# A change to a kernel

A Trainium2 kernel in raw Bass. Each change is traced through the code before it is run; then its result is given, and at the end why.

## The inputs

From the reference program:

~~~python
kernel_name = 'mk_decoder_postln_d1_seqx_r4_565eb8'
~~~

The reference program's inputs, by name, type and shape:

~~~text
x: float32 [8, 512, 256]
ctx_1024: float32 [8, 512, 256]
L0_attn_Wq: float32 [256, 256]
L0_attn_bq: float32 [256]
L0_attn_Wk: float32 [256, 64]
L0_attn_bk: float32 [64]
L0_attn_Wv: float32 [256, 64]
L0_attn_bv: float32 [64]
L0_attn_Wo: float32 [256, 256]
L0_attn_bo: float32 [256]
L0_xattn_W_Q: float32 [16, 256, 64]
L0_xattn_W_K: float32 [16, 256, 64]
L0_xattn_W_V: float32 [16, 256, 64]
L0_xattn_W_O: float32 [16, 64, 256]
L0_xattn_b_Q: float32 [16, 64]
L0_xattn_b_K: float32 [16, 64]
L0_xattn_b_V: float32 [16, 64]
L0_xattn_b_O: float32 [256]
L0_ffn_gate_w: float32 [256, 64]
L0_ffn_shared_gate_w: float32 [256, 1]
L0_ffn_shared_gate_up_w: float32 [256, 1024]
L0_ffn_shared_down_w: float32 [512, 256]
L0_ffn_expert_gate_up_w: float32 [64, 256, 256]
L0_ffn_expert_down_w: float32 [64, 128, 256]
~~~

## The kernel

This version passes the check below. Parts that the changes do not touch are left out, as marked.

~~~python
from contextlib import ExitStack
import concourse.bass as bass
from concourse import mybir
F32 = mybir.dt.float32
F32R = mybir.dt.float32r
BF16 = mybir.dt.bfloat16
U32 = mybir.dt.uint32
ALU = mybir.AluOpType
ACT = mybir.ActivationFunctionType
AX_X = mybir.AxisListType.X
P = 128
B, SEQ, D = 8, 512, 256
TOK = B * SEQ
NT = SEQ // P
DC = D // P
H = 16
UNITS = H // 2
HD1, KV1 = 16, 4
HD2 = 64
STEPS = UNITS * NT
E, TOPK, CAP = 64, 8, 128
FS = 512
FI = 128
ROW = D + E
# ... lines 25 to 31 left out
TURNS = E // EU
def self_attention_timeline():
    pairs = [(g, i) for g in range(KV1) for i in range(2 * NT)]
# ... lines 35 to 42 stand in the diff
        if x + AHEAD < len(pairs):
            order.append(("M", pairs[x + AHEAD]))
            if pairs[x + AHEAD][1] == 2 * NT - 1:
                later.append((x + 2, ("NT", pairs[x + AHEAD][0])))
        order.append(("X", (g, i)))
        for due in [d for d in later if d[0] <= x]:
            order.append(due[1])
            later.remove(due)
        if i % 2 == 1:
# ... lines 52 to 58 stand in the diff
    for n in range(STEPS + 3):
        score = [("S2", n)] if n < STEPS else []
        transposes = [("T2", n - 2)] if 0 <= n - 2 < STEPS else []
# ... lines 62 to 68 stand in the diff
        if n < STEPS and n % 2 == 0:
            order.append(("pick", n // 2))
# ... lines 71 to 83 stand in the diff
        "SM": ["sm"], "RS": ["rs"],
        "o1": ["o1"], "x1T": ["x1T"], "Q2": ["q2"], "K2": ["k2"], "PV2": ["PV2"], "o2": ["o2"], "x2T": ["x2T"],
        "gate": ["gate"], "keys": ["keys"], "down": ["down"]}
# ... lines 87 to 103 stand in the diff
            return stack.enter_context(nc.sbuf_tensor(name, shape, dt))
        def psum(name, shape, dt=F32):
            return stack.enter_context(nc.psum_tensor(name, shape, dt))
        def sem(name):
            return stack.enter_context(nc.semaphore(name))
        q_parts = nc.dram_tensor("q_parts", (2, H * HD1, SEQ), F32).ap()
# ... lines 110 to 118 left out
        wq1 = sb("wq1", [P, DC, H * HD1])
        wk1 = sb("wk1", [P, DC, KV1 * HD1])
        wv1 = sb("wv1", [P, DC, KV1 * HD1])
        wo1 = sb("wo1", [P, KV1, D])
        wq2 = sb("wq2", [P, DC, H * HD2])
        wk2 = sb("wk2", [P, DC, H * HD2])
        wv2 = sb("wv2", [P, DC, H * HD2])
        wo2 = sb("wo2", [P, UNITS, D])
        gw = sb("gw", [P, DC, E + 1])
        supw = sb("supw", [P, DC, 2 * FS])
        sdownw = sb("sdownw", [P, FS // P, D])
        bq1c = sb("bq1c", [P, DC])
        bk1c = sb("bk1c", [KV1 * HD1, 1])
        bv1r = sb("bv1r", [P, KV1 * HD1])
        bqc = sb("bqc", [P, UNITS])
        bkc = sb("bkc", [P, UNITS])
        bvc = sb("bvc", [P, UNITS])
        bo1r = sb("bo1r", [P, D])
        bo2r = sb("bo2r", [P, D])
# ... lines 138 to 140 left out
        xs = sb("xs", [P, NT, D])
        cs = sb("cs", [P, NT, D])
        xT = sb("xT", [P, DC, SEQ])
        cT = sb("cT", [P, DC, SEQ])
        x1s = sb("x1s", [P, NT, D])
        x2s = sb("x2s", [P, NT, ROW])
        parts = sb("parts", [P, 2, 2, SEQ], F32R)
        k1parts = sb("k1parts", [KV1 * HD1, 2, SEQ], F32R)
        q1st = sb("q1st", [P, 4, SEQ], F32R)
        k1st = sb("k1st", [P, KV1, SEQ], F32R)
        k2z = sb("k2z", [P, 2, 2, 2, SEQ], F32R)
        q_slots = [q1st[:, :, :], parts[:, :, :, :].rearrange("p a b n -> p (a b) n"),
                   k2z[:, 0, :, :, :].rearrange("p a b n -> p (a b) n")]
        KQ = 4 * HD1 + 1
        v1s = sb("v1s", [P, NT, KV1, 32])
        v2s = sb("v2s", [P, NT, H * HD2])
        negmax1 = sb("negmax1", [P, 2, 4, NT])
        negrow = sb("negrow", [4 * NT, P], F32R)
# ... lines 159 to 161 left out
        pT = sb("pT", [P, 2, 2, NT, SEQ])
# ... lines 163 to 177 left out
        keyv = probs[:, 1, 1, 0:NT * E].rearrange("p (t h e) -> p t h e", t=2, h=2)
        top8 = sb("top8", [P, NT, TOPK])
        gtmp = sb("gtmp", [P, NT, 4])
# ... lines 181 to 189 stand in the diff
        idx = sb("idx", [P, E], U32)
# ... lines 191 to 198 left out
        yo = xT[:, :, :].rearrange("p c (b n) -> p (c b) n", b=2)
        fin = [xs[:], x1s[:]]
# ... lines 201 to 207 stand in the diff
        consts = sem("consts")
        id_zero = sem("id_zero")
        ones_done = sem("ones_done")
        wprep = sem("wprep")
        g_ready = sem("g_ready")
        g_done = [sem("g_done0"), sem("g_done1")]
        hi_done = sem("hi_done")
        base1 = sem("base1")
        base2 = sem("base2")
        parts_out = sem("parts_out")
        kparts_out = sem("kparts_out")
        k1_in = sem("k1_in")
        q1_in = [sem(f"q1_in{i}") for i in range(3)]
        nm_in = [sem(f"nm_in{i}") for i in range(3)]
# ... lines 222 to 233 left out
        res_done = sem("res_done")
# ... lines 235 to 249 left out
        batch_out = sem("batch_out")
# ... lines 251 to 267 left out
        e_yo = sem("e_yo")
# ... lines 269 to 280 stand in the diff
            return g_done[g_index[use, n] % 2]
        def s_written(eng, b, kind, n):
            eng.wait_ge(s_ready, b * NS + s_index[kind, n] + 1)
        def s_landed(eng, b, *steps):
            need = {}
# ... lines 286 to 288 left out
            for k, count in sorted(need.items()):
                eng.wait_ge(s_done[k], 1 + b * (NS // 2) + count)
# ... lines 291 to 294 left out
        def alone(eng):
# ... lines 296 to 301 stand in the diff
        def turn(eng, copy, b, n):
            u, qt = n // NT, n % NT
            nk = qt + 1
            eng.wait_ge(t_ready, step_no(b, n) + 1)
            if u >= 2:
                g_written(eng, b, "PV2", u - 2)
            copy(pT[:, u % 2, :, 0:nk, qt * P:(qt + 1) * P],
                 T[:, :, 0:nk * P].rearrange("p j (k n) -> p j k n", k=nk)).then_inc(pt_ready, 1)
# ... lines 310 to 380 stand in the diff
                    if not first_turn:
# ... lines 382 to 388 stand in the diff
                sp.dma_start(both[:, half * CAP:(half + 1) * CAP], found[half * E:(half + 1) * E, :]).then_inc(moved, 16)
            with sp.Fori(1, TURNS) as r:
                weights(r)
            for s in range(EU):
                sp.wait_ge(y_add[s], 16 * TURNS)
# ... lines 394 to 413 left out
        def _(pool):
# ... lines 415 to 430 left out
            nc.gpsimd.iota(token_key[:], pattern=[[-P, NT]], base=TOK, channel_multiplier=-1,
                           allow_small_or_imprecise_dtypes=True).then_inc(consts, 1)
            nc.gpsimd.iota(slot_no[:], pattern=[[0, 1]], base=0, channel_multiplier=1,
                           allow_small_or_imprecise_dtypes=True).then_inc(consts, 1)
            pool.wait_ge(id_zero, 2)
            nc.gpsimd.affine_select(out=ident[:], in_=ident[:], compare_op=ALU.not_equal, fill=1.0, base=0,
                                    pattern=[[-1, P]], channel_multiplier=1).then_inc(consts, 1)
            nc.gpsimd.affine_select(out=maskb[:], in_=maskb[:], compare_op=ALU.is_ge, fill=MASKED, base=0,
# ... lines 439 to 455 stand in the diff
                nc.gpsimd.tensor_scalar(varps[:], mv[:, :, 1], EPS, None, ALU.add).then_inc(ve_done, 1)
                pool.wait_ge(ve_done, k + 1)
                nc.gpsimd.tensor_tensor(rstd[:], varps[:], minus_half[:], ALU.pow).then_inc(rs_done, 1)
            with pool.Fori(0, B) as b:
                for kind, n in order:
                    if kind == "ln1":
                        inverse_deviation(2 * b)
# ... lines 463 to 471 stand in the diff
                                                ALU.add).then_inc(base2, 1)
                    elif kind == "keys":
                        pool.wait_ge(keyv_done, 1 + b + 1)
                        pool.dma_start(table[bass.ds(b * SEQ, SEQ), :].rearrange("(t p) n -> p t n", p=P), x2s[:]).then_inc(table_out, 16)
# ... lines 476 to 505 left out
            with pool.Fori(0, B) as b:
                inverse_deviation(2 * B + b)
        @block.tensor
# ... lines 509 to 523 stand in the diff
                for t in range(NT):
                    i = nc.tensor.transpose(dst[:, t * P:(t + 1) * P], src[:, t, c * P:(c + 1) * P], ident[:])
                i.then_inc(g_ready, 1)
            def product(dst, lhs, rhs):
                n = len(lhs)
                for i, (a, m) in enumerate(zip(lhs, rhs)):
                    last = nc.tensor.matmul(dst, a, m, start=(i == 0), stop=(i == n - 1))
                return last
            def scores(b, kind, n):
# ... lines 533 to 561 stand in the diff
                        if n == (0, 0):
                            pe.wait_ge(k1_in, 64 * (b + 1))
                        if i == 0:
                            pe.wait_ge(q1_in[g % 3], 80 * (b * (2 if g % 3 == 0 else 1) + g // 3 + 1))
# ... lines 566 to 584 left out
                    elif kind == "PV1":
                        g, kt = n
# ... lines 587 to 594 stand in the diff
                        if kt == NT - 1:
                            at.then_inc(z_ready, 1)
                    elif kind == "SM":
                        pe.wait_ge(z_copied, b * KV1 + n + 1)
# ... lines 599 to 602 left out
                    elif kind == "RS":
# ... lines 604 to 608 left out
                        at.then_inc(g_ready, 1)
# ... lines 610 to 615 stand in the diff
                            dst = bank(b, "o2", n, *(("PV2", u) for u in range(UNITS)))
# ... lines 617 to 620 left out
                        i.then_inc(g_ready, 1)
                    elif kind == "x1T":
# ... lines 623 to 632 stand in the diff
                        w = (qt + 1) * P
                        if qt == 0:
                            g_landed(pe, b, "q2", u)
# ... lines 636 to 639 left out
                        for j in range(2):
                            dst = bank2[:, j, 0:w]
                            hi = parts[:, u % 2, 0, qt * P:(qt + 1) * P]
# ... lines 643 to 656 left out
                    elif kind == "PV2":
# ... lines 658 to 665 left out
                        i.then_inc(g_ready, 1)
                    elif kind == "x2T":
# ... lines 668 to 673 stand in the diff
                                        [gw[:, c, :] for c in range(DC)])
                        i.then_inc(g_ready, 1)
# ... lines 676 to 734 left out
        def _(a):
            def evac(b, use, n, dst, bias=None):
                g_written(a, b, use, n)
                if bias is None:
                    nc.scalar.copy(dst, g_bank(use, n)).then_inc(g_sem(use, n), 1)
                else:
                    nc.scalar.activation(dst, g_bank(use, n), ACT.Identity, bias=bias).then_inc(g_sem(use, n), 1)
            def softmax(b, n):
# ... lines 743 to 746 left out
                for j in range(2):
# ... lines 748 to 773 stand in the diff
                        nc.scalar.activation(parts[:, n % 2, 0, :], g_bank("q2", n), ACT.Identity, bias=bqc[:, n:n + 1]).then_inc(hi_done, 1)
                    elif kind == "K2":
                        g_written(a, b, "k2", n)
# ... lines 777 to 779 left out
                        i.then_inc(hi_done, 1)
                    elif kind == "NT":
                        g_written(a, b, "nt", n)
                        if n >= 1:
                            a.wait_ge(nm_in[(n - 1) % 3], 16 * (b * (2 if (n - 1) % 3 == 0 else 1) + (n - 1) // 3 + 1))
                        nc.scalar.copy(negrow[:], g_bank("nt", n)[0:4 * NT, 0:P]).then_inc(g_sem("nt", n), 1)
# ... lines 786 to 791 stand in the diff
                        nc.scalar.copy(zT[:, n, :], T[:, n % 2, :]).then_inc(z_copied, 1)
# ... lines 793 to 798 left out
                    elif kind == "gate":
                        a.wait_ge(gmax_done, b + 1)
                        for t in range(NT):
                            nc.scalar.activation(gexp[:, t, :], g_bank("gate", 0)[:, t * (E + 1):t * (E + 1) + E], ACT.Exp,
                                                 bias=gneg[:, t:t + 1], accum_out=gsum[:, t:t + 1])
# ... lines 804 to 818 left out
            def experts(r, first_turn=False):
                for s in range(EU):
# ... lines 821 to 823 left out
                    nc.scalar.copy(xgT[:, s % PU, :], S[:, s % PU // 2, s % 2, 0:D]).then_inc(e_trs, 1)
# ... lines 825 to 827 left out
            with a.Fori(1, TURNS) as r:
                experts(r)
# ... lines 830 to 839 stand in the diff
                nc.vector.tensor_reduce(negmax[:, n % 4, :], s_slot("S2", n)[:, :, 0:w], AX_X, ALU.max, negate=True).then_inc(nm_ready, 1)
            def divide(b, n):
# ... lines 842 to 844 left out
                v.wait_ge(rr_ready, step_no(b, n) + 1)
# ... lines 846 to 859 stand in the diff
                                            ALU.subtract, ALU.mult).then_inc(ln_done, 1)
            def search(src, dst, r, at):
# ... lines 862 to 864 left out
                nc.vector.max(dst[:, 8 * r:8 * r + 8], src).then_inc(pick, 1)
                v.wait_ge(pick, at + 2 * r + 1)
                alone(v)
                nc.vector.match_replace(src, dst[:, 8 * r:8 * r + 8], src, 0.0).then_inc(pick, 1)
            nc.vector.memset(q1st[:].bitcast(F32), 0.0).then_inc(ones_done, 1)
            nc.vector.memset(parts[:].bitcast(F32), 0.0).then_inc(ones_done, 1)
            nc.vector.memset(k1st[KQ - 1:, :, :].bitcast(F32), 0.0).then_inc(ones_done, 1)
# ... lines 872 to 892 stand in the diff
                            nc.vector.tensor_copy(v2s[:, n // 2, 512:1024], g_bank("V2", n)).then_inc(g_sem("V2", n), 1)
# ... lines 894 to 905 stand in the diff
                            v.wait_ge(kept, 1 + b)
# ... lines 907 to 932 left out
                    elif kind in ("o1", "o2"):
                        tile = x1s if kind == "o1" else x2s
                        if n == 0:
                            v.wait_ge(*((base1, 1 + b + 1) if kind == "o1" else (base2, b + 1)))
                        g_written(v, b, kind, n)
                        dst = tile[:, 2 * n:2 * n + 2, 0:D]
# ... lines 939 to 948 stand in the diff
                        nc.vector.tensor_reduce(gneg[:], logits, AX_X, ALU.max, negate=True).then_inc(gmax_done, 1)
                        g_landed(v, b, "gate", 0)
# ... lines 951 to 1045 left out
            with v.Fori(0, B // 2) as k:
                for half in range(2):
                    v.wait_ge(f_in[half], 32 * (k + 1))
                    for t in range(2):
# ... lines 1050 to 1056 stand in the diff
        "L0_ffn_shared_gate_up_w", "L0_ffn_shared_down_w", "L0_ffn_expert_gate_up_w", "L0_ffn_expert_down_w"]
def kernel(**inputs):
# ... lines 1059 to 1064 left out
    for name in _INS:
        a = _np.ascontiguousarray(inputs[name])
        arrays[f"in_{name}_dram"] = a
        args.append(nc.dram_tensor(f"in_{name}_dram", a.shape, _mybir.dt.from_np(a.dtype), kind="ExternalInput").ap())
# ... lines 1069 to 1072 left out
~~~

## The check

Each version is built for the chip and then run in the instruction-level simulator with its race detector on. The run must end, and the outputs must be finite and agree with the reference within bounds. A version can fail by a data race, a semaphore race, a deadlock, NaN or inf, wrong values, a read of memory that it has not written, or a refusal by the build. The simulator fills memory that was never written with NaN and refuses most reads of bytes that still belong to an earlier tile. The race detector takes semaphore waits and drains, with what follows from them, as order. Queue order serves between TensorE's matmuls and transposes, except in the row-tile case below; on another engine it does not order a compute instruction's write after an earlier compute instruction's read, whatever the distance. It also counts as data races, when nothing orders them, two engines on one PSUM bank and 32-partition quadrant, reads included; two matmuls from different row tiles of one tiling mode into one bank and quadrant; and two Pool instructions in which different Q7 cores both read or both write the same 16 partitions, the cores being counted from each operand's start partition. A wait on an engine's compute instruction covers its earlier compute instructions. Most reads of SBUF or PSUM bytes last written under another tensor's name are refused, padding included.

## Change 1, to the kernel above

~~~diff
--- before.py
+++ after.py
@@ -35,8 +35,8 @@
     order, later = [], []
     for m in range(AHEAD):
         order.append(("M", pairs[m]))
-        if m % 3 == 0:
-            order.append(("V2", 1 + m // 3))
+        if m % 3 == 1:
+            order.append(("V2", m // 3))
         if m == 2 * NT:
             order.append(("NT", 0))
     for x, (g, i) in enumerate(pairs):
@@ -52,7 +52,7 @@
             later.append((x + 1, ("PV1", (g, i // 2))))
         if i == 2 * NT - 1:
             later += [(x + 2, ("E1", g)), (x + 3, ("SM", g)), (x + 5, ("RS", g))]
-    order += [("PV1", (KV1 - 1, NT - 1)), ("E1", KV1 - 1), ("V2", 5), ("SM", KV1 - 1), ("V2", 6), ("RS", KV1 - 1)]
+    order += [("PV1", (KV1 - 1, NT - 1)), ("E1", KV1 - 1), ("V2", 4), ("SM", KV1 - 1), ("V2", 5), ("RS", KV1 - 1)]
     return order
 def cross_attention_timeline(engine):
     order = [("Q2", 0)]
@@ -62,7 +62,7 @@
         division = [("R2", n - 1)] if 0 <= n - 1 < STEPS else []
         order += transposes + score if engine == "scalar" else score + division + transposes
         if n < STEPS and n // NT + 1 < UNITS:
-            if n % NT == 1:
+            if n % NT == 1 and n // NT >= 1:
                 order.append(("K2", n // NT + 1))
             if n % NT == 2:
                 order.append(("Q2", n // NT + 1))
@@ -71,13 +71,18 @@
         if n >= 3 and (n - 3) % NT == NT - 1:
             order.append(("PV2", (n - 3) // NT))
     return order
+def head_timeline():
+    return ([("xT", c) for c in range(DC)] + [("q1", c) for c in range(DC)] + [("k1", 0), ("v1", 0)] +
+            [("cT", c) for c in range(DC)])
 def batch_timeline(engine):
-    t = [("xT", c) for c in range(DC)] + [("q1", c) for c in range(DC)] + [("k1", 0), ("v1", 0)]
-    t += [("cT", c) for c in range(DC)] + [("V2", 0)]
-    t += self_attention_timeline()
-    t += [("o1", i) for i in range(2)] + [("V2", 7), ("K2", 0), ("ln1", 0)] + [("x1T", c) for c in range(DC)]
-    t += cross_attention_timeline(engine)
-    t += [("o2", i) for i in range(2)] + [("ln2", 0)] + [("x2T", c) for c in range(DC)]
+    t = self_attention_timeline()
+    fill = [("V2", 6), ("V2", 7), ("K2", 0), ("K2", 1)]
+    ln1 = [("ln1", 0), ("norm1", 0)]
+    t += [("o1", i) for i in range(2)] + (ln1 + fill if engine == "vector" else fill + ln1)
+    t += [("x1T", c) for c in range(DC)] + cross_attention_timeline(engine)
+    t += [("o2", i) for i in range(2)] + [("ln2", 0)]
+    head = head_timeline()
+    t += head[:3] + [("norm2", 0)] + head[3:] + [("x2T", c) for c in range(DC)]
     t += [("gate", 0), ("up", 0), ("up", 1), ("keys", 0), ("up", 2), ("up", 3)] + [("down", i) for i in range(2)]
     return t
 USES = {"xT": ["xT"], "q1": ["q1"], "k1": ["k1"], "v1": ["v1"], "cT": ["cT"], "V2": ["V2"], "NT": ["nt"],
@@ -87,17 +92,26 @@
 def build(nc, x, ctx, Wq1, bq1, Wk1, bk1, Wv1, bv1, Wo1, bo1, WQ, WK, WV, WO, bQ, bK, bV, bO,
           gate_w, sgate_w, sup_w, sdown_w, eup_w, edown_w, out):
     order = batch_timeline("tensor")
+    head = head_timeline()
+    g_first = {}
+    for kind, n in head:
+        for use in USES[kind]:
+            g_first[use, n] = len(g_first)
+    G0 = len(g_first)
     g_index = {}
     for kind, n in order:
         for use in USES.get(kind, []):
             g_index[use, n] = len(g_index)
     NG = len(g_index)
-    assert NG % 2 == 0
+    assert NG % 2 == 0 and G0 % 2 == 0 and all((g_first[use] - g_index[use]) % 2 == 0 for use in g_first)
     s_index = {}
     for kind, n in order:
         if kind in ("M", "X", "S2", "up"):
             s_index[kind, n] = len(s_index)
     NS = len(s_index)
+    HI_PARTS = ("q1", "k1", "K2", "Q2")
+    hi_first = {event: i for i, event in enumerate([event for event in head if event[0] in HI_PARTS])}
+    hi_index = {event: i for i, event in enumerate([event for event in batch_timeline("scalar") if event[0] in HI_PARTS])}
     assert NS % 2 == 0
     with ExitStack() as stack:
         def sb(name, shape, dt=F32):
@@ -181,9 +195,9 @@
         sig = sb("sig", [P, NT])
         keys = sb("keys", [P, CAP + SEQ // 2])
         found = sb("found", [P, CAP])
-        hid = v2s[:, 0:2, :].rearrange("p a (b n) -> p (a b) n", b=2)
-        tnh = v2s[:, 2, :].rearrange("p (s n) -> p s n", s=2)
-        y0s = v2s[:, 3, :].rearrange("p (t n) -> p t n", t=NT)
+        hid = pT[:, 0, 0, :, :]
+        tnh = pT[:, 0, 1, 0:2, :]
+        y0s = pT[:, 0, 1, 2:4, :].rearrange("p a (b n) -> p (a b) n", b=2)
         both = pT[0:E, 0, 1, 1, 0:2 * CAP]
         first = pT[0:E, 0, 1, 2, 0:CAP]
         idxf = pT[:, 0, 1, 3, 0:2 * E].rearrange("p (a e) -> p a e", a=2)
@@ -201,7 +215,10 @@
         fin1 = [cs[:], x2s[:, :, 0:D]]
         zero = sb("zero", [P, SEQ])
         zero_row = zero[0:1, :].rearrange("p (o n) -> p o n", o=1).to_broadcast([1, 4, SEQ])
-        w_in = sem("w_in")
+        w_head = sem("w_head")
+        w_values = sem("w_values")
+        w_cross = sem("w_cross")
+        w_ffn = sem("w_ffn")
         passed = sem("passed")
         x_in = sem("x_in")
         c_in = sem("c_in")
@@ -269,12 +286,18 @@
         y_add = [sem(f"y_add{i}") for i in range(EU)]
         f_in = [sem(f"f_in{i}") for i in range(2)]
         f_out = [sem(f"f_out{i}") for i in range(2)]
-        NW = 26
+        FIRST = None
+        def g_uses(b, use, n):
+            return g_first[use, n] + 1 if b is FIRST else G0 + b * NG + g_index[use, n] + 1
+        def g_done_count(b, k):
+            return 1 + k // 2 + 1 if b is FIRST else 1 + (G0 // 2) + b * (NG // 2) + k // 2 + 1
         def g_written(eng, b, use, n):
-            eng.wait_ge(g_ready, b * NG + g_index[use, n] + 1)
+            eng.wait_ge(g_ready, g_uses(b, use, n))
+        def head_no(b):
+            return 0 if b is FIRST else b + 1
         def g_landed(eng, b, use, n):
-            g = g_index[use, n]
-            eng.wait_ge(g_done[g % 2], 1 + b * (NG // 2) + g // 2 + 1)
+            g = (g_first if b is FIRST else g_index)[use, n]
+            eng.wait_ge(g_done[g % 2], g_done_count(b, g))
         def g_bank(use, n):
             return G[:, g_index[use, n] % 2, :]
         def g_sem(use, n):
@@ -296,6 +319,7 @@
             eng.sem_inc(passed, 1)
         def out_of(s):
             return [T, G][s % PU // 2][:, s % 2, :]
+        W_CROSS = 13
         ROUND_STEPS = 2 * CAP // 8
         def step_no(b, n):
             return b * STEPS + n
@@ -310,71 +334,62 @@
         block = stack.enter_context(nc.Block())
         @block.sync
         def _(sp):
-            loads = [
-                (wq1[:], Wq1.rearrange("(c p) n -> p c n", p=P)),
-                (wk1[:], Wk1.rearrange("(c p) n -> p c n", p=P)),
-                (wv1[:], Wv1.rearrange("(c p) n -> p c n", p=P)),
-                (bq1c[:], bq1.rearrange("(c p) -> p c", p=P)),
-                (bv1r[:], bv1.rearrange("(o n) -> o n", o=1).to_broadcast([P, KV1 * HD1])),
-                (bk1c[:], bk1.rearrange("(p o) -> p o", o=1)),
-                (bo1r[:], bo1.rearrange("(o n) -> o n", o=1).to_broadcast([P, D])),
-                (bo2r[:], bO.rearrange("(o n) -> o n", o=1).to_broadcast([P, D])),
-                (bqc[:], bQ.rearrange("(u j) e -> (j e) u", j=2)),
-                (bkc[:], bK.rearrange("(u j) e -> (j e) u", j=2)),
-                (bvc[:], bV.rearrange("(u j) e -> (j e) u", j=2)),
-                (wo2[:], WO.rearrange("(u j) e d -> (j e) u d", j=2)),
-                (gw[:, :, 0:E], gate_w.rearrange("(c p) n -> p c n", p=P)),
-                (gw[:, :, E:E + 1], sgate_w.rearrange("(c p) n -> p c n", p=P)),
-                (supw[:], sup_w.rearrange("(c p) n -> p c n", p=P)),
-                (sdownw[:], sdown_w.rearrange("(c p) n -> p c n", p=P)),
-            ]
-            for w, src in ((wq2, WQ), (wk2, WK), (wv2, WV)):
-                for c in range(DC):
-                    loads.append((w[:, c, :].rearrange("p (h e) -> p h e", h=H),
-                                  src[:, c * P:(c + 1) * P, :].rearrange("h p e -> p h e")))
-            sp.wait_ge(id_zero, 2)
-            for g in range(4):
-                loads.append((wo1[32 * g:32 * g + HD1, :, :],
-                              Wo1[4 * g * HD1:4 * (g + 1) * HD1, :].rearrange("(kv d) n -> d kv n", kv=KV1)))
-            assert len(loads) == NW, len(loads)
-            for dst, src in loads:
-                sp.dma_start(dst, src, allow_slow_non_contiguous=True).then_inc(w_in, 16)
-            with sp.Fori(0, B) as b:
-                sp.wait_ge(base1, 1 + b)
-                sp.dma_start(xs[:], x[bass.ds(b, 1)].rearrange("o (t p) d -> p (o t) d", p=P)).then_inc(x_in, 16)
-                sp.dma_start(cs[:], ctx[bass.ds(b, 1)].rearrange("o (t p) d -> p (o t) d", p=P)).then_inc(c_in, 16)
+            for dst, src in (
+                    (wq1[:], Wq1.rearrange("(c p) n -> p c n", p=P)),
+                    (bq1c[:], bq1.rearrange("(c p) -> p c", p=P)),
+                    (wk1[:], Wk1.rearrange("(c p) n -> p c n", p=P)),
+                    (bk1c[:], bk1.rearrange("(p o) -> p o", o=1)),
+                    (wv1[:], Wv1.rearrange("(c p) n -> p c n", p=P)),
+                    (bv1r[:], bv1.rearrange("(o n) -> o n", o=1).to_broadcast([P, KV1 * HD1])),
+                    (bo1r[:], bo1.rearrange("(o n) -> o n", o=1).to_broadcast([P, D]))):
+                sp.dma_start(dst, src, allow_slow_non_contiguous=True).then_inc(w_head, 16)
+            def load_inputs(batch):
+                sp.dma_start(xs[:], x[batch].rearrange("o (t p) d -> p (o t) d", p=P)).then_inc(x_in, 16)
+                sp.dma_start(cs[:], ctx[batch].rearrange("o (t p) d -> p (o t) d", p=P)).then_inc(c_in, 16)
+            def load_group(g):
+                dst = q_slots[g % 3]
+                for blk, part in enumerate((0, 1, 0, 1)):
+                    sp.dma_start(dst[blk * HD1:(blk + 1) * HD1, :, :].bitcast(F32),
+                                 q_parts[part, 4 * g * HD1:4 * (g + 1) * HD1, :].rearrange("(h d) n -> d h n", d=HD1)
+                                 ).then_inc(q1_in[g % 3], 16)
+                sp.dma_start(dst[KQ - 1:KQ, :, :].bitcast(F32), zero_row[:, :, :]).then_inc(q1_in[g % 3], 16)
+            def spread_parts(b):
                 for c in range(DC):
                     g_landed(sp, b, "q1", c)
                     for part in range(2):
                         sp.dma_start(q_parts[part, c * P:(c + 1) * P, :], parts[:, c, part, :].bitcast(F32)).then_inc(parts_out, 16)
                 g_landed(sp, b, "k1", 0)
                 sp.dma_start(k_parts.rearrange("s r n -> r s n"), k1parts[:].bitcast(F32)).then_inc(kparts_out, 16)
-                sp.wait_ge(kparts_out, 16 * (b + 1))
+                sp.wait_ge(kparts_out, 16 * (head_no(b) + 1))
                 for blk, part in enumerate((0, 0, 1, 1)):
                     sp.dma_start(k1st[blk * HD1:(blk + 1) * HD1, :, :].bitcast(F32),
                                  k_parts[part].rearrange("(h d) n -> d h n", d=HD1)).then_inc(k1_in, 16)
-                sp.wait_ge(parts_out, 1 + 64 * (b + 1))
-                def load_group(g):
-                    dst = q_slots[g % 3]
-                    for blk, part in enumerate((0, 1, 0, 1)):
-                        sp.dma_start(dst[blk * HD1:(blk + 1) * HD1, :, :].bitcast(F32),
-                                     q_parts[part, 4 * g * HD1:4 * (g + 1) * HD1, :].rearrange("(h d) n -> d h n", d=HD1)
-                                     ).then_inc(q1_in[g % 3], 16)
-                    sp.dma_start(dst[KQ - 1:KQ, :, :].bitcast(F32), zero_row[:, :, :]).then_inc(q1_in[g % 3], 16)
-                def place_maxima(g):
-                    g_landed(sp, b, "nt", g)
-                    sp.dma_start(q_slots[g % 3][KQ - 1:KQ, :, :].bitcast(F32),
-                                 negrow[:].bitcast(F32)).then_inc(nm_in[g % 3], 16)
+                sp.wait_ge(parts_out, 1 + 64 * (head_no(b) + 1))
                 for g in range(3):
                     load_group(g)
-                place_maxima(0)
-                place_maxima(1)
+                g_written(sp, b, "cT", 1)
+                alone(sp)
+                sp.wait_ge(base1, 1 + head_no(b) + 1)
+                alone(sp)
+            def place_maxima(b, g):
+                g_landed(sp, b, "nt", g)
+                sp.dma_start(q_slots[g % 3][KQ - 1:KQ, :, :].bitcast(F32),
+                             negrow[:].bitcast(F32)).then_inc(nm_in[g % 3], 16)
+            load_inputs(slice(0, 1))
+            sp.wait_ge(consts, 14)
+            sp.wait_ge(ones_done, 4)
+            spread_parts(FIRST)
+            with sp.Fori(0, B) as b:
+                load_inputs(bass.ds((b + 1) % B, 1))
+                place_maxima(b, 0)
+                place_maxima(b, 1)
                 s_written(sp, b, "X", (0, 2 * NT - 1))
                 load_group(3)
-                place_maxima(2)
-                place_maxima(3)
+                place_maxima(b, 2)
+                place_maxima(b, 3)
                 s_written(sp, b, "X", (2, 2 * NT - 1))
                 sp.dma_start(q_slots[2][KQ - 1:KQ, :, :].bitcast(F32), zero_row[:, :, :]).then_inc(zero_in, 16)
+                spread_parts(b)
             def weights(r, first_turn=False):
                 for s in range(EU):
                     n = r * EU + s
@@ -382,7 +397,11 @@
                         sp.wait_ge(e_down, n + 1 - EU)
                     sp.dma_start(wup[:, s, :, :], eup_w[bass.ds(n, 1)].rearrange("o (c p) n -> p (o c) n", p=P)).then_inc(we_in[s], 16)
                     sp.dma_start(wdn[:, s, :], edown_w[bass.ds(n, 1)].rearrange("o p n -> p (o n)")).then_inc(we_in[s], 16)
+            sp.wait_ge(k1_in, 64 * (B + 1))
+            for g in range(3):
+                sp.wait_ge(q1_in[g], 80 * (2 * B + 1 if g == 0 else B + 1))
             g_landed(sp, B - 1, "down", 1)
+            sp.wait_ge(batch_out, 1 + B)
             weights(0, first_turn=True)
             sp.wait_ge(pick, (B + 1) * ROUND_STEPS)
             for half in range(2):
@@ -439,17 +458,25 @@
                                     pattern=[[-1, P]], channel_multiplier=1).then_inc(consts, 1)
             pool.wait_ge(consts, 13)
             nc.gpsimd.tensor_copy(identb[:], ident[:]).then_inc(consts, 1)
+            pool.wait_ge(w_head, 16 * 7)
+            nc.gpsimd.tensor_scalar(wq1[:], wq1[:], HD1 ** -0.5, None, ALU.mult).then_inc(wprep, 1)
+            nc.gpsimd.tensor_scalar(bq1c[:], bq1c[:], HD1 ** -0.5, None, ALU.mult).then_inc(wprep, 1)
+            def residual1(b):
+                pool.wait_ge(x_in, 16 * (head_no(b) + 1))
+                if b is not FIRST:
+                    g_written(pool, b, "x1T", 1)
+                nc.gpsimd.tensor_tensor(x1s[:], xs[:], bo1r[:].rearrange("p (o n) -> p o n", o=1).to_broadcast([P, NT, D]),
+                                        ALU.add).then_inc(base1, 1)
+            residual1(FIRST)
+            pool.wait_ge(w_cross, 16 * W_CROSS)
+            nc.gpsimd.tensor_scalar(bqc[:], bqc[:], HD2 ** -0.5, None, ALU.mult).then_inc(wprep, 1)
+            nc.gpsimd.tensor_scalar(wq2[:], wq2[:], HD2 ** -0.5, None, ALU.mult).then_inc(wprep, 1)
             for i in range(4):
                 pool.dma_start(sums[1][i * 1024:(i + 1) * 1024, :].rearrange("(a p) n -> p a n", p=P),
                                zero[:, 0:D].rearrange("p (o n) -> p o n", o=1).to_broadcast([P, 8, D])).then_inc(zero_out, 16)
             for i in range(2):
                 pool.dma_start(sums[i][TOK:NROW, :], zero[:, 0:D]).then_inc(zero_out, 16)
             pool.dma_start(table[TOK:NROW, :], zero[:, 0:ROW]).then_inc(zero_out, 16)
-            pool.wait_ge(w_in, 16 * (NW))
-            nc.gpsimd.tensor_scalar(wq1[:], wq1[:], HD1 ** -0.5, None, ALU.mult).then_inc(wprep, 1)
-            nc.gpsimd.tensor_scalar(bq1c[:], bq1c[:], HD1 ** -0.5, None, ALU.mult).then_inc(wprep, 1)
-            nc.gpsimd.tensor_scalar(wq2[:], wq2[:], HD2 ** -0.5, None, ALU.mult).then_inc(wprep, 1)
-            nc.gpsimd.tensor_scalar(bqc[:], bqc[:], HD2 ** -0.5, None, ALU.mult).then_inc(wprep, 1)
             def inverse_deviation(k):
                 pool.wait_ge(ag_done, NT * (k + 1))
                 alone(pool)
@@ -463,9 +490,7 @@
                     elif kind == "ln2":
                         inverse_deviation(2 * b + 1)
                     if kind == "k1":
-                        pool.wait_ge(x_in, 16 * (b + 1))
-                        nc.gpsimd.tensor_tensor(x1s[:], xs[:], bo1r[:].rearrange("p (o n) -> p o n", o=1).to_broadcast([P, NT, D]),
-                                                ALU.add).then_inc(base1, 1)
+                        residual1(b)
                     elif kind == "ln1":
                         pool.wait_ge(ln_done, (2 * b + 1) * NT)
                         nc.gpsimd.tensor_tensor(x2s[:, :, 0:D], x1s[:], bo2r[:].rearrange("p (o n) -> p o n", o=1).to_broadcast([P, NT, D]),
@@ -509,15 +534,16 @@
         def _(pe):
             pe.wait_ge(consts, 14)
             pe.wait_ge(ones_done, 4)
-            pe.wait_ge(wprep, 4)
+            pe.wait_ge(wprep, 2)
             def bank(b, use, n, *results):
-                g = g_index[use, n]
-                need = {g % 2: g // 2}
+                index = g_first if b is FIRST else g_index
+                g = index[use, n]
+                need = {g % 2: g - 2}
                 for r in results:
-                    k = g_index[r]
-                    need[k % 2] = max(need.get(k % 2, 0), k // 2 + 1)
-                for k, count in sorted(need.items()):
-                    pe.wait_ge(g_done[k], 1 + b * (NG // 2) + count)
+                    need[index[r] % 2] = max(need.get(index[r] % 2, -2), index[r])
+                for parity, k in sorted(need.items()):
+                    if b is not FIRST or k >= 0:
+                        pe.wait_ge(g_done[parity], g_done_count(b, k))
                 return G[:, g % 2, :]
             def transposed(b, use, c, src):
                 dst = bank(b, use, c)
@@ -533,29 +559,37 @@
                 k = s_index[kind, n]
                 pe.wait_ge(s_done[k % 2], 1 + b * (NS // 2) + k // 2)
                 return S[:, k % 2, :, :]
+            def head_part(b, kind, n):
+                if kind == "xT":
+                    pe.wait_ge(x_in, 16 * (head_no(b) + 1))
+                    transposed(b, "xT", n, xs)
+                elif kind == "cT":
+                    pe.wait_ge(c_in, 16 * (head_no(b) + 1))
+                    transposed(b, "cT", n, cs)
+                elif kind == "q1":
+                    product(bank(b, "q1", n, ("xT", 0), ("xT", 1)), [wq1[:, c, n * P:(n + 1) * P] for c in range(DC)],
+                            [xT[:, c, :] for c in range(DC)]).then_inc(g_ready, 1)
+                elif kind == "k1":
+                    product(bank(b, "k1", 0)[0:KV1 * HD1, :], [wk1[:, c, :] for c in range(DC)],
+                            [xT[:, c, :] for c in range(DC)]).then_inc(g_ready, 1)
+                elif kind == "v1":
+                    dst = bank(b, "v1", 0)
+                    for t in range(NT):
+                        i = product(dst[:, t * 64:(t + 1) * 64], [xT[:, c, t * P:(t + 1) * P] for c in range(DC)],
+                                    [wv1[:, c, :] for c in range(DC)])
+                    i.then_inc(g_ready, 1)
+            for kind, n in head:
+                head_part(FIRST, kind, n)
+            for c in range(DC):
+                g_landed(pe, FIRST, "cT", c)
             with pe.Fori(0, B) as b:
                 for kind, n in order:
-                    if kind == "xT":
-                        pe.wait_ge(x_in, 16 * (b + 1))
-                        transposed(b, "xT", n, xs)
-                    elif kind == "cT":
-                        pe.wait_ge(c_in, 16 * (b + 1))
-                        transposed(b, "cT", n, cs)
-                    elif kind == "q1":
-                        product(bank(b, "q1", n, ("xT", 0), ("xT", 1)), [wq1[:, c, n * P:(n + 1) * P] for c in range(DC)],
-                                [xT[:, c, :] for c in range(DC)]).then_inc(g_ready, 1)
-                    elif kind == "k1":
-                        product(bank(b, "k1", 0)[0:KV1 * HD1, :], [wk1[:, c, :] for c in range(DC)],
-                                [xT[:, c, :] for c in range(DC)]).then_inc(g_ready, 1)
-                    elif kind == "v1":
-                        dst = bank(b, "v1", 0)
-                        for t in range(NT):
-                            i = product(dst[:, t * 64:(t + 1) * 64], [xT[:, c, t * P:(t + 1) * P] for c in range(DC)],
-                                        [wv1[:, c, :] for c in range(DC)])
-                        i.then_inc(g_ready, 1)
+                    if (kind, n) in head:
+                        head_part(b, kind, n)
                     elif kind == "V2":
                         t, half = n // 2, n % 2
-                        product(bank(b, "V2", n, ("cT", 0), ("cT", 1)), [cT[:, c, t * P:(t + 1) * P] for c in range(DC)],
+                        pe.wait_ge(w_values, 16 * DC) if n == 0 else None
+                        product(bank(b, "V2", n), [cT[:, c, t * P:(t + 1) * P] for c in range(DC)],
                                 [wv2[:, c, half * 512:(half + 1) * 512] for c in range(DC)]).then_inc(g_ready, 1)
                     elif kind == "M":
                         g, i = n
@@ -587,8 +621,6 @@
                         s_landed(pe, b, ("X", (g, 2 * kt)), ("X", (g, 2 * kt + 1)))
                         if kt == 0 and g >= 2:
                             pe.wait_ge(z_copied, b * KV1 + g - 1)
-                        if kt == 0:
-                            g_landed(pe, b, "v1", 0) if g == 0 else None
                         for h in range(4):
                             at = nc.tensor.matmul(T[32 * h:32 * h + 32, g % 2, :], v1s[:, kt, g, :], p1[:, kt, h, :],
                                                   start=(kt == 0), stop=(kt == NT - 1), skip_group_check=True)
@@ -610,6 +642,7 @@
                     elif kind in ("o1", "o2"):
                         w, chunks = (wo1, KV1) if kind == "o1" else (wo2, UNITS)
                         if kind == "o1":
+                            pe.wait_ge(w_cross, 16 * W_CROSS) if n == 0 else None
                             pe.wait_ge(z_divided, KV1 * (b + 1))
                             dst = bank(b, "o1", n)
                         else:
@@ -623,10 +656,12 @@
                         pe.wait_ge(ln_done, (2 * b + 1) * NT)
                         transposed(b, "x1T", n, x1s)
                     elif kind == "Q2":
+                        pe.wait_ge(wprep, 4) if n == 0 else None
                         product(bank(b, "q2", n, ("x1T", 0), ("x1T", 1)), [wq2[:, c, n * P:(n + 1) * P] for c in range(DC)],
                                 [xT[:, c, :] for c in range(DC)]).then_inc(g_ready, 1)
                     elif kind == "K2":
-                        product(bank(b, "k2", n, ("cT", 0), ("cT", 1)), [wk2[:, c, n * P:(n + 1) * P] for c in range(DC)],
+                        pe.wait_ge(w_cross, 16 * W_CROSS) if n == 0 else None
+                        product(bank(b, "k2", n), [wk2[:, c, n * P:(n + 1) * P] for c in range(DC)],
                                 [cT[:, c, :] for c in range(DC)]).then_inc(g_ready, 1)
                     elif kind == "S2":
                         u, qt = n // NT, n % NT
@@ -668,6 +703,7 @@
                         pe.wait_ge(ln_done, (2 * b + 2) * NT)
                         transposed(b, "x2T", n, x2s)
                     elif kind == "gate":
+                        pe.wait_ge(w_ffn, 16 * 4)
                         dst = bank(b, "gate", 0, ("x2T", 0), ("x2T", 1))
                         for t in range(NT):
                             i = product(dst[:, t * (E + 1):(t + 1) * (E + 1)], [xT[:, c, t * P:(t + 1) * P] for c in range(DC)],
@@ -748,26 +784,56 @@
                     i = nc.scalar.activation(probs[:, n % 2, j, 0:w], s_slot("S2", n)[:, j, 0:w], ACT.Exp, bias=negmax[:, n % 4, j:j + 1],
                                              accum_out=rowsum[:, n % 4, j:j + 1])
                 i.then_inc(s_sem("S2", n), 1)
+            for c in range(DC):
+                a.dma_start(wv2[:, c, :].rearrange("p (h e) -> p h e", h=H),
+                            WV[:, c * P:(c + 1) * P, :].rearrange("h p e -> p h e"), allow_slow_non_contiguous=True).then_inc(w_values, 16)
+            cross_loads = [
+                (bkc[:], bK.rearrange("(u j) e -> (j e) u", j=2)),
+                (bqc[:], bQ.rearrange("(u j) e -> (j e) u", j=2)),
+                (bvc[:], bV.rearrange("(u j) e -> (j e) u", j=2)),
+                (bo2r[:], bO.rearrange("(o n) -> o n", o=1).to_broadcast([P, D])),
+                (wo2[:], WO.rearrange("(u j) e d -> (j e) u d", j=2)),
+            ]
+            for w, src in ((wk2, WK), (wq2, WQ)):
+                for c in range(DC):
+                    cross_loads.append((w[:, c, :].rearrange("p (h e) -> p h e", h=H),
+                                        src[:, c * P:(c + 1) * P, :].rearrange("h p e -> p h e")))
+            a.wait_ge(id_zero, 2)
+            for g in range(4):
+                cross_loads.append((wo1[32 * g:32 * g + HD1, :, :],
+                                    Wo1[4 * g * HD1:4 * (g + 1) * HD1, :].rearrange("(kv d) n -> d kv n", kv=KV1)))
+            assert len(cross_loads) == W_CROSS
+            for dst, src in cross_loads:
+                a.dma_start(dst, src, allow_slow_non_contiguous=True).then_inc(w_cross, 16)
+            for dst, src in ((gw[:, :, 0:E], gate_w), (gw[:, :, E:E + 1], sgate_w), (supw[:], sup_w), (sdownw[:], sdown_w)):
+                a.dma_start(dst, src.rearrange("(c p) n -> p c n", p=P), allow_slow_non_contiguous=True).then_inc(w_ffn, 16)
             a.wait_ge(consts, 14)
             a.wait_ge(ones_done, 4)
-            a.wait_ge(wprep, 4)
+            a.wait_ge(wprep, 2)
+            def head_part(b, kind, n):
+                if kind == "xT":
+                    evac(b, kind, n, xT[:, n, :])
+                elif kind == "cT":
+                    evac(b, kind, n, cT[:, n, :])
+                elif kind == "q1":
+                    g_written(a, b, "q1", n)
+                    a.wait_ge(parts_out, 1 + 64 * head_no(b))
+                    nc.scalar.activation(parts[:, n, 0, :], g_bank("q1", n), ACT.Identity, bias=bq1c[:, n:n + 1]).then_inc(hi_done, 1)
+                elif kind == "k1":
+                    g_written(a, b, "k1", 0)
+                    nc.scalar.activation(k1parts[:, 0, :], g_bank("k1", 0)[0:64, :], ACT.Identity, bias=bk1c[:]).then_inc(hi_done, 1)
+            for kind, n in head:
+                head_part(FIRST, kind, n)
             with a.Fori(0, B) as b:
                 for kind, n in batch_timeline("scalar"):
-                    if kind in ("xT", "x1T", "x2T"):
+                    if (kind, n) in head:
+                        head_part(b, kind, n)
+                    elif kind in ("x1T", "x2T"):
                         evac(b, kind, n, xT[:, n, :])
-                    elif kind == "cT":
-                        evac(b, kind, n, cT[:, n, :])
-                    elif kind == "q1":
-                        g_written(a, b, "q1", n)
-                        a.wait_ge(parts_out, 1 + 64 * b)
-                        nc.scalar.activation(parts[:, n, 0, :], g_bank("q1", n), ACT.Identity, bias=bq1c[:, n:n + 1]).then_inc(hi_done, 1)
-                    elif kind == "k1":
-                        g_written(a, b, "k1", 0)
-                        nc.scalar.activation(k1parts[:, 0, :], g_bank("k1", 0)[0:64, :], ACT.Identity, bias=bk1c[:]).then_inc(hi_done, 1)
                     elif kind == "V2":
                         if n >= NT or n % 2 == 0:
-                            if n == 6:
-                                a.wait_ge(batch_out, 1 + b)
+                            if n == 0:
+                                a.wait_ge(w_cross, 16 * W_CROSS)
                             evac(b, "V2", n, v2s[:, n // 2, n % 2 * 512:(n % 2 + 1) * 512])
                     elif kind == "Q2":
                         g_written(a, b, "q2", n)
@@ -786,6 +852,8 @@
                     elif kind == "X":
                         g, i = n
                         s_written(a, b, "X", n)
+                        if n == (0, 0):
+                            a.wait_ge(batch_out, 1 + b)
                         nc.scalar.activation(p1[:, i // 2, 2 * (i % 2):2 * (i % 2) + 2, :], s_slot("X", n), ACT.Exp).then_inc(s_sem("X", n), 1)
                     elif kind == "E1":
                         a.wait_ge(z_ready, b * KV1 + n + 1)
@@ -830,10 +898,9 @@
             hidden(TURNS, -1)
         @block.vector
         def _(v):
-            def low_part(b, use, n, dst, src, bias, hi, count):
-                v.wait_ge(hi_done, count)
+            def low_part(b, event, dst, src, bias, hi):
+                v.wait_ge(hi_done, hi_first[event] + 1 if b is FIRST else len(hi_first) + b * len(hi_index) + hi_index[event] + 1)
                 return nc.vector.scalar_tensor_tensor(out=dst, in0=src, scalar=bias, in1=hi.bitcast(F32), op0=ALU.add, op1=ALU.subtract)
-            HI = DC + 1 + 2 * UNITS
             def maxima(b, n):
                 w = (n % NT + 1) * P
                 s_written(v, b, "S2", n)
@@ -846,14 +913,16 @@
                 for j in range(2):
                     i = nc.vector.tensor_scalar(probs[:, n % 2, j, 0:w], probs[:, n % 2, j, 0:w], rrow[:, n % 4, j:j + 1], None, ALU.mult)
                 i.then_inc(pn_ready, 1)
-            def layernorm(k, tile):
-                v.wait_ge(res_done, 2 * (k + 1))
-                for t in range(NT):
+            def statistics(k, tile, half):
+                v.wait_ge(res_done, 2 * k + half + 1)
+                for t in (2 * half, 2 * half + 1):
                     nc.vector.bn_stats(stats[:, t, :], tile[:, t, 0:D]).then_inc(st_done, 1)
+            def aggregate(k):
                 v.wait_ge(st_done, NT * (k + 1))
                 alone(v)
                 for t in range(NT):
                     nc.vector.bn_aggr(mv[:, t, :], stats[:, t, :]).then_inc(ag_done, 1)
+            def normalize(k, tile):
                 v.wait_ge(rs_done, k + 1)
                 for t in range(NT):
                     nc.vector.tensor_scalar(tile[:, t, 0:D], tile[:, t, 0:D], mv[:, t, 0:1], rstd[:, t:t + 1],
@@ -872,21 +941,24 @@
             v.wait_ge(ones_done, 3)
             nc.vector.memset(k1st[KQ - 1:KQ, :, :].bitcast(F32), 1.0).then_inc(ones_done, 1)
             v.wait_ge(consts, 14)
-            v.wait_ge(wprep, 4)
+            v.wait_ge(wprep, 2)
+            def head_part(b, kind, n):
+                if kind == "q1":
+                    low_part(b, ("q1", n), parts[:, n, 1, :], g_bank("q1", n), bq1c[:, n:n + 1], parts[:, n, 0, :]).then_inc(g_sem("q1", n), 1)
+                elif kind == "k1":
+                    low_part(b, ("k1", 0), k1parts[:, 1, :], g_bank("k1", 0)[0:64, :], bk1c[:], k1parts[:, 0, :]).then_inc(g_sem("k1", 0), 1)
+                elif kind == "v1":
+                    g_written(v, b, "v1", 0)
+                    for t in range(NT):
+                        i = nc.vector.tensor_tensor(v1s[:, t, :, 0:HD1], g_bank("v1", 0)[:, t * 64:(t + 1) * 64].rearrange("p (h d) -> p h d", h=KV1),
+                                                    bv1r[:].rearrange("p (h d) -> p h d", h=KV1), ALU.add)
+                    i.then_inc(g_sem("v1", 0), 1)
+            for kind, n in head:
+                head_part(FIRST, kind, n)
             with v.Fori(0, B) as b:
                 for kind, n in batch_timeline("vector"):
-                    if kind == "q1":
-                        low_part(b, "q1", n, parts[:, n, 1, :], g_bank("q1", n), bq1c[:, n:n + 1], parts[:, n, 0, :],
-                                 b * HI + n + 1).then_inc(g_sem("q1", n), 1)
-                    elif kind == "k1":
-                        low_part(b, "k1", 0, k1parts[:, 1, :], g_bank("k1", 0)[0:64, :], bk1c[:], k1parts[:, 0, :],
-                                 b * HI + DC + 1).then_inc(g_sem("k1", 0), 1)
-                    elif kind == "v1":
-                        g_written(v, b, "v1", 0)
-                        for t in range(NT):
-                            i = nc.vector.tensor_tensor(v1s[:, t, :, 0:HD1], g_bank("v1", 0)[:, t * 64:(t + 1) * 64].rearrange("p (h d) -> p h d", h=KV1),
-                                                        bv1r[:].rearrange("p (h d) -> p h d", h=KV1), ALU.add)
-                        i.then_inc(g_sem("v1", 0), 1)
+                    if (kind, n) in head:
+                        head_part(b, kind, n)
                     elif kind == "V2":
                         if n < NT and n % 2 == 1:
                             g_written(v, b, "V2", n)
@@ -894,12 +966,11 @@
                     elif kind == "K2":
                         for j in range(2):
                             r = slice(64 * j, 64 * j + 64)
-                            i = low_part(b, "k2", n, k2z[r, j, n % 2, 1, :], g_bank("k2", n)[r, :], bkc[r, n:n + 1],
-                                         k2z[r, j, n % 2, 0, :], b * HI + DC + 1 + 2 * n + 1)
+                            i = low_part(b, ("K2", n), k2z[r, j, n % 2, 1, :], g_bank("k2", n)[r, :], bkc[r, n:n + 1],
+                                         k2z[r, j, n % 2, 0, :])
                         i.then_inc(g_sem("k2", n), 1)
                     elif kind == "Q2":
-                        low_part(b, "q2", n, parts[:, n % 2, 1, :], g_bank("q2", n), bqc[:, n:n + 1], parts[:, n % 2, 0, :],
-                                 b * HI + DC + 1 + 2 * n + 2).then_inc(g_sem("q2", n), 1)
+                        low_part(b, ("Q2", n), parts[:, n % 2, 1, :], g_bank("q2", n), bqc[:, n:n + 1], parts[:, n % 2, 0, :]).then_inc(g_sem("q2", n), 1)
                     elif kind == "pick":
                         if n == 0:
                             v.wait_ge(keys_in, 1 + b)
@@ -939,10 +1010,11 @@
                         nc.vector.tensor_tensor(dst, g_bank(kind, n).rearrange("p (t n) -> p t n", t=2), dst, ALU.add).then_inc(res_done, 1)
                         v.wait_ge(res_done, 4 * b + (0 if kind == "o1" else 2) + n + 1)
                         v.sem_inc(g_sem(kind, n), 1)
-                    elif kind == "ln1":
-                        layernorm(2 * b, x1s)
-                    elif kind == "ln2":
-                        layernorm(2 * b + 1, x2s)
+                        statistics(2 * b + (kind == "o2"), tile, n)
+                    elif kind in ("ln1", "ln2"):
+                        aggregate(2 * b + (kind == "ln2"))
+                    elif kind in ("norm1", "norm2"):
+                        normalize(2 * b + (kind == "norm2"), x1s if kind == "norm1" else x2s)
                     elif kind == "gate":
                         g_written(v, b, "gate", 0)
                         logits = g_bank("gate", 0)[:, 0:NT * (E + 1)].rearrange("p (t e) -> p t e", t=NT)[:, :, 0:E]
@@ -1050,7 +1122,9 @@
                         part = slice(2 * t, 2 * t + 2)
                         nc.vector.tensor_tensor(fin[half][:, part, :], fin[half][:, part, :], fin1[half][:, part, :],
                                                 ALU.add).then_inc(res_done, 1)
-                    layernorm(2 * B + 2 * k + half, fin[half])
+                        statistics(2 * B + 2 * k + half, fin[half], t)
+                    aggregate(2 * B + 2 * k + half)
+                    normalize(2 * B + 2 * k + half, fin[half])
 _INS = ["x", "ctx_1024", "L0_attn_Wq", "L0_attn_bq", "L0_attn_Wk", "L0_attn_bk", "L0_attn_Wv", "L0_attn_bv",
         "L0_attn_Wo", "L0_attn_bo", "L0_xattn_W_Q", "L0_xattn_W_K", "L0_xattn_W_V", "L0_xattn_W_O",
         "L0_xattn_b_Q", "L0_xattn_b_K", "L0_xattn_b_V", "L0_xattn_b_O", "L0_ffn_gate_w", "L0_ffn_shared_gate_w",
~~~

### Trace

1. The diff, in order.
 - Self-attention timeline: V2 moves from 1..4 at m%3==0 to 0..3 at m%3==1; the tail carries V2 4 and 5.
 - Cross timeline: K2 1 leaves unit 0. `head_timeline` is split out, runs once before the loop and again near the end of each batch.
 - G numbering: `g_first`, `G0`; hi numbering: `hi_first`, `hi_index`.
 - `hid`, `tnh`, `y0s` move from v2s to pT[:, 0].
 - `w_in` becomes `w_head`, `w_values`, `w_cross`, `w_ffn`.
 - SP: prefetch of the next batch's inputs and `spread_parts`; new waits before `weights`.
 - Pool: `residual1`, weight scaling split in two.
 - PE: `bank`, `head_part`, dropped waits on cT and v1.
 - Scalar: weight DMAs; the `batch_out` wait moves from V2 6 to X (0,0).
 - Vector: layernorm split into statistics, aggregate and normalize.

2. V2 list. The old list needed m = 0, 3, 6, 9 to give V2 1..4, with 5, 6, 0 and 7 elsewhere, so AHEAD is 10, 11 or 12. The new one needs m = 1, 4, 7, 10. Is V2 3 lost? It would be at AHEAD = 10, and then NG would be odd and the assertion would stop the build. AHEAD is on an omitted line. At 11 or 12 all eight V2 appear.

3. G counts. The head has xT 0,1; q1 2,3; k1 4; v1 5; cT 6,7, so G0 = 8. With all V2, NG = 4 nt + 8 sm/rs + 2 o1 + 32 (V2, K2, Q2, PV2) + 2 x1T + 2 o2 + 8 head + 2 x2T + gate + keys + 2 down = 64. The in-loop head starts at 64-14 = 50, even, so the parity assertion holds. `g_done_count(b, -2)` gives 1+4+32b+0, the end of the previous trip. For FIRST, cT 1 asks k = 5: 1+2+1 = 4, which is the initial 1 plus xT1, q1 1 and v1. After FIRST each parity stands at 5, which trip 0 index 0 requires. Trip 7 asks 5+224. These fit.

4. Dropped waits on cT and v1. Could PV1 read v1s early? cT 1 reuses v1's bank, so `bank` waits for v1 before it. Could V2 of the next batch read stale cT? FIRST ends with `g_landed(pe, FIRST, "cT", c)`; inside the loop x2T 0 and 1 follow cT 0 and 1 on the same parities and wait for them. Both close.

5. Inputs and x1s. Loads total 1+8. The head of trip b waits x_in 16*(b+2): FIRST 16, trip 0 32, trip 7 144. xs and cs are reloaded only after `g_written(sp, b, "cT", 1)` and base1 of head_no+2. base1 is 1 initially by the old counts, 2 after FIRST; o1 of trip b asks b+2, and trip b's own residual comes later. Does Pool overwrite x1s while its own ln1 addition reads it? Queue order would not settle that. The addition increments base2, Vector's o2 waits base2 b+1, later ag_done follows, and Pool waits ag_done in ln2 before k1. PE's reads are covered by `g_written(pool, b, "x1T", 1)`.

6. q1/k1 redistribution. q1_in[0]: FIRST 80, then group 3 and the next group 0 in each trip; PE asks 80*(2b+1), then 80*(2b+2). q1_in[1] and [2] need 80*(b+1), k1_in 64*(b+1). The closing SP waits 80*(2B+1), 80*(B+1) and 64*(B+1) match. parts_out: scalar asks 1 for FIRST and 1+64*(b+1) in trip b, what earlier spreads produced. Does the earlier load into parts and k2z hit live S2 operands? `g_landed(sp, b, "q1", c)` follows q1 on PE, which is issued after all S2, and PE matmuls complete in program order. q_parts and k_parts are rewritten only after PE waited for loads of their old content. k2z's row KQ-1 is zeroed on zero_in after X (2,7); the line that waits on zero_in is omitted. K2 1 writes rows 0:64 for j=0 and 64:128 for j=1, off row 64 of j=0, after all M on PE.

7. hi_done. FIRST gives 3. Trips use the scalar order, in which K2 0, K2 1, then the rest and q1, q1, k1 appear. Vector asks by event, not by position, so its different place for K2 does not matter. Each scalar event raises one.

8. pT aliases. Shapes: hid [P,4,512], tnh [P,2,512], y0s (2 2) by 256 = [P,4,256], all as before. Unit 6 was the last user of slot 0, and PV2 6 precedes `up` on PE. The next unit-0 `turn` has no PV2 wait; is hid still being read? It waits t_ready from transposes that PE issues after down. y0s leaves through batch_out; X (0,0) on scalar waits 1+b, and PV1, hence the later T2, depends on X. After the loop `both` is written behind SP's batch_out 1+B. PV2's operand slices are omitted; if it read blocks above the diagonal, older bytes of pT would matter there, but `turn` writes only 0:nk, which suits a causal read.

9. Weights. w_head counts seven DMAs; Pool waits 112 before wprep 1 and 2, so PE, scalar and vector inherit wk1, bk1c and bv1r. W_CROSS = 5+4+4 = 13. Pool waits it before scaling bqc and wq2; PE waits it before o1, and wprep 4 before Q2. Scalar's V2 0 also waits it, so bkc is covered, and Vector inherits through hi_done. w_values is 32, w_ffn 64 for four DMAs. wo1's zero fill is covered by scalar's id_zero wait. SP's FIRST loads wait ones_done 4 and consts 14, behind the memsets.

10. Layernorm. `statistics` asks 2k+half+1: for o1 4b+n+1, for o2 4b+2+n+1, the same value as the wait above it. In the final loop K = 2B+2k+half gives 2K+t+1, two increments per K. stats is rewritten only after rs_done, which follows ag_done. mv is rewritten at ln2 after PE's x1T wait on ln_done reached Vector through o2; for the next ln1 x2T gives the same. The Trainium skill says a Vector read after write needs a semaphore; st_done and res_done supply it.

11. Cycles. Vector does ln1 and norm1 before K2 0; PE does K2 before x1T. norm1 needs only Pool, and Pool needs ag_done, so x1T gets its bank once Vector reaches K2. At the batch end Vector takes q1 0 before norm2; scalar's q1 0 needs PE's q1 0 and earlier parts_out, and x2T waits for norm2 later. SP loads the next inputs at the trip's start, ahead of the head that needs them. No cycle appears.

12. Weighing. The riskiest new access is y0s and hid in pT slot 0 against the next batch's `turn`; the `batch_out` wait at X (0,0), with PE order into t_ready, closes it. What remains open lies in omitted lines: AHEAD, the zero_in wait and PV2's slices. The counts agree on first, middle and last trips, so the forecast is that the version passes.

Verdict before the run: it passes the check (chance of passing: 75 in 100).

### Result

The version passed the check.

## Why change 1 passed

A near version failed with a semaphore race:

~~~text
SemaphoreRace: The program ends on core 0 but no engine of the core is ordered after these semaphore increments. Wait for each on core 0 before the program ends (a plain Pool drain also waits for Pool's own DMAs):
  semaphore $120 q1_in0: SP (I-171) (incremented it to 1360)
  semaphore $121 q1_in1: SP (I-176) (incremented it to 720)
  semaphore $122 q1_in2: SP (I-181) (incremented it to 720)
~~~

From that version to this one:

~~~diff
--- before.py
+++ after.py
@@ -99,5 +99,4 @@
             g_first[use, n] = len(g_first)
     G0 = len(g_first)
-    assert G0 % 2 == 0
     g_index = {}
     for kind, n in order:
@@ -105,5 +104,5 @@
             g_index[use, n] = len(g_index)
     NG = len(g_index)
-    assert NG % 2 == 0
+    assert NG % 2 == 0 and G0 % 2 == 0 and all((g_first[use] - g_index[use]) % 2 == 0 for use in g_first)
     s_index = {}
     for kind, n in order:
@@ -370,5 +369,7 @@
                     load_group(g)
                 g_written(sp, b, "cT", 1)
+                alone(sp)
                 sp.wait_ge(base1, 1 + head_no(b) + 1)
+                alone(sp)
             def place_maxima(b, g):
                 g_landed(sp, b, "nt", g)
@@ -397,4 +398,7 @@
                     sp.dma_start(wup[:, s, :, :], eup_w[bass.ds(n, 1)].rearrange("o (c p) n -> p (o c) n", p=P)).then_inc(we_in[s], 16)
                     sp.dma_start(wdn[:, s, :], edown_w[bass.ds(n, 1)].rearrange("o p n -> p (o n)")).then_inc(we_in[s], 16)
+            sp.wait_ge(k1_in, 64 * (B + 1))
+            for g in range(3):
+                sp.wait_ge(q1_in[g], 80 * (2 * B + 1 if g == 0 else B + 1))
             g_landed(sp, B - 1, "down", 1)
             sp.wait_ge(batch_out, 1 + B)
~~~

The easiest place to break was the tail of the new prefetch. `spread_parts` runs once before the loop and again at the end of each of the 8 trips. Trip 7 therefore loads the parts of batch 0 again, since `load_inputs(bass.ds((b + 1) % B, 1))` wraps around, and no later trip uses them.

The increments on `q1_in[0]` end at 80·17 = 1360, and those on `q1_in[1]` and `q1_in[2]` at 80·9 = 720. PE's last waits ask only 80·(2·7+2) = 1280 and 80·8 = 640. The final 80 on each had no waiter in the near version. The message names exactly 1360, 720 and 720, and gives the rule for them: some engine must be ordered after each of these increments before the program ends.

The passing version adds `sp.wait_ge(q1_in[g], 80 * (2 * B + 1 if g == 0 else B + 1))`, which asks those values, and `sp.wait_ge(k1_in, 64 * (B + 1))`, which asks 576. PE asks `k1_in` for only 512, yet the message does not list it; no printed line explains that.

The near diff also adds two `alone(sp)` calls around the `base1` wait and a stronger parity assertion. The message ties neither to the failure. Inside the loop, `head_no`, `g_done_count` and `hi_first`/`hi_index` keep the prologue and the trips on one count.

On a chip. No chip run of this version is shown, and a pass in the simulator leaves that open.

The trace in hindsight. The forecast was right. Step 6 decided it: it counted the closing waits, and 1360, 720, 720 and 576 agree with the increments. It said only that they "match", without asking what would happen with no waiter for trip 7's loads; step 12 ranked the pT slot highest instead.



Steps 2, 6 and 8 rested partly on left-out lines: AHEAD, the zero_in wait, the y0s store and PV2's slices. The pass settles these doubts for the simulator only. Step 5 did not discuss the two `alone(sp)` calls, whose printed body is `eng.sem_inc(passed, 1)`.

To carry over. When a loop is changed to prefetch for the next trip, compare the last trip's semaphore totals with the largest value any engine waits for. Under this checker every DMA increment, including that of an unused prefetch, must be ordered before the program ends.
